# A change to a kernel

A Trainium2 kernel in Tile for eight cores. Each change is traced through the code before it is run; then its result is given, and at the end why.

## The inputs

From the reference program:

~~~python
kernel_name = 'mk_adj_resnorm_d2_adj_r2_251bb5'
~~~

The reference program's inputs, by name, type and shape, before any split over the cores:

~~~text
x: bfloat16 [64, 128, 256]
adj: bfloat16 [64, 128, 128]
L0_gnn_W: bfloat16 [256, 512]
L1_gnn_W1: bfloat16 [512, 256]
L1_gnn_b1: bfloat16 [512]
L1_gnn_gamma: bfloat16 [512]
L1_gnn_beta: bfloat16 [512]
L1_gnn_W2: bfloat16 [256, 512]
L1_gnn_b2: bfloat16 [256]
~~~

## The kernel

This version passes the check below.

~~~python
import concourse.bass as bass
import concourse.tile as tile
from concourse import mybir
from concourse.libnrt import (
    PhysicalAddress,
    get_dma_mask_from_physical,
    logical_to_physical_core_id,
)
BF = mybir.dt.bfloat16
F32 = mybir.dt.float32
ALU = mybir.AluOpType
ACTF = mybir.ActivationFunctionType
AX = mybir.AxisListType
NG = 8
R = 4
GP = 2
P = 128
def input_shard_spec():
    ax = ("core_a", "core_b", "hbm")
    return {"x": (ax, None, None), "adj": (ax, None, None)}
def route(arm):
    rank = arm.logical % 8
    zero = logical_to_physical_core_id(arm.logical - rank, arm.node_id_4, trn_type="TRN2")
    pa = PhysicalAddress.from_phys(zero)
    mask = 0
    if rank:
        mask = get_dma_mask_from_physical(arm.pa.phys, zero)
    return rank, pa, mask
def kernel(tc, ins, outs):
    nc = tc.nc
    x, adj = ins["x"], ins["adj"]
    W, W1, W2 = ins["L0_gnn_W"], ins["L1_gnn_W1"], ins["L1_gnn_W2"]
    b1, gam, bet, b2 = ins["L1_gnn_b1"], ins["L1_gnn_gamma"], ins["L1_gnn_beta"], ins["L1_gnn_b2"]
    out = outs[0]
    V, S, T, G = nc.vector, nc.scalar, nc.tensor, nc.gpsimd
    PO, AC = "pool", "act"
    with (
        tc.sbuf_pool(name="const", bufs=1) as cp,
        tc.sbuf_pool(name="work", bufs=2) as wp,
        tc.psum_pool(name="p3", bufs=3) as p3,
        tc.psum_pool(name="p1", bufs=1) as p1,
    ):
        a_sb = cp.tile([P, NG, P], BF, name="a_sb")
        x_sb = cp.tile([P, NG, 256], BF, name="x_sb")
        w_sb = cp.tile([P, 2, 512], BF, name="w_sb")
        w1_sb = cp.tile([P, 4, 256], BF, name="w1_sb")
        w2_sb = cp.tile([P, 2, 512], BF, name="w2_sb")
        rows = cp.tile([1, 3, 512], BF, name="rows")
        pr = cp.tile([P, NG, P], BF, name="pr")
        qb2 = cp.tile([P, 256], BF, name="qb2")
        ones = cp.tile([P, 256], BF, name="ones")
        V.memset(ones[:], 1.0)
        G.memset(qb2[:], 0.0)
        ar = adj[:, :, :].rearrange("g i j -> i g j")
        xr = x[:, :, :].rearrange("g n f -> n g f")
        nc.sync.dma_start(out=a_sb[:, 0:4], in_=ar[:, 0:4])
        nc.scalar.dma_start(out=x_sb[:, 0:2], in_=xr[:, 0:2])
        nc.sync.dma_start(out=w_sb[:], in_=W[:, :].rearrange("(k p) f -> p k f", p=P))
        nc.scalar.dma_start(out=w1_sb[:], in_=W1[:, :].rearrange("(k p) f -> p k f", p=P))
        nc.sync.dma_start(out=a_sb[:, 4:8], in_=ar[:, 4:8])
        nc.scalar.dma_start(out=w2_sb[:], in_=W2[:, :].rearrange("(k p) f -> p k f", p=P))
        nc.sync.dma_start(out=rows[0:1, 0], in_=b1[:].unsqueeze(0))
        nc.sync.dma_start(out=rows[0:1, 1], in_=gam[:].unsqueeze(0))
        nc.sync.dma_start(out=rows[0:1, 2], in_=bet[:].unsqueeze(0))
        nc.sync.dma_start(out=x_sb[:, 2:4], in_=xr[:, 2:4])
        nc.sync.dma_start(out=x_sb[:, 4:8], in_=xr[:, 4:8])
        nc.sync.dma_start(out=qb2[1:2, :], in_=b2[:].unsqueeze(0))
        act0 = cp.tile([P, 1], F32, name="act0")
        S.activation(act0[:], ones[:, 0:1], ACTF.Sqrt)
        eps = cp.tile([P, 1], F32, name="eps")
        V.memset(eps[:], 1e-5)
        ident = cp.tile([P, P], BF, name="ident")
        G.memset(ident[:], 0.0)
        G.affine_select(out=ident[:], in_=ident[:], compare_op=ALU.not_equal, fill=1.0,
                        base=0, pattern=[[-1, P]], channel_multiplier=1)
        rhs = cp.tile([P, NG, 2, P], BF, name="rhs")
        G.tensor_copy(rhs[:, :, 0], ident[:].unsqueeze(1).broadcast_to([P, NG, P]))
        hhb = [cp.tile([P, 4, GP, 130], BF, name=f"hh{i}") for i in range(3)]
        for t_ in hhb:
            V.memset(t_[:, :, :, 128:129], 1.0 / 512)
        V.memset(pr[:], 0.0)
        G.memset(pr[0:2], 1.0)
        def ps(tag, shape, dt=F32):
            return (p3 if tag == "a" else p1).tile(shape, dt, tag=tag, name="ps_" + tag)
        def warm(n):
            w_ = ps("st", [P, 256])
            for _ in range(n):
                T.matmul(w_[:], ones[:, 0:P], ones[:], start=True, stop=True)
        def bc(ap, k):
            return ap.unsqueeze(2).broadcast_to([P, 4, k])
        h = cp.tile([P, NG, P], BF, name="h")
        hT = cp.tile([P, NG, P], BF, name="hTm")
        hTB = cp.tile([P, NG, P], BF, name="hTB")
        hTD = cp.tile([P, NG, P], BF, name="hTD")
        pT = cp.tile([P, NG, P], BF, name="pT")
        D_ = [dict(), dict()]
        def n_deg(q):
            gs = slice(q * 4, q * 4 + 4)
            D_[q]["deg"] = deg = cp.tile([P, 4], F32, name=f"deg{q}")
            V.tensor_reduce(deg[:], a_sb[:, gs], axis=AX.X, op=ALU.add)
            V.tensor_scalar(h[:, gs], a_sb[:, gs], 0.0, None, ALU.not_equal)
            V.tensor_scalar_max(deg[:], deg[:], 1e-6)
            V.reciprocal(deg[:], deg[:])
        def n_an(q, eng):
            deg = D_[q]["deg"]
            D_[q]["an"] = an = cp.tile([P, 4, P], BF, name=f"an{q}")
            if eng == PO:
                G.tensor_tensor(an[:], a_sb[:, q * 4:q * 4 + 4], bc(deg[:], P), ALU.mult)
            else:
                for g in range(4):
                    V.tensor_scalar_mul(an[:, g], a_sb[:, q * 4 + g], deg[:, g:g + 1])
        def n_tr(q, tag):
            an = D_[q]["an"]
            tp = ps(tag, [P, 4, P], BF)
            for g in range(4):
                T.transpose(tp[:, g], an[:, g], ident[:])
            S.copy(rhs[:, q * 4:q * 4 + 4, 1], tp[:])
        def c_w(q, tag):
            D_[q]["sp"] = sp = ps(tag, [P, 32])
            for g in range(4):
                T.matmul(sp[:, g:g + 1], a_sb[0:1, q * 4 + g, :], ones[0:1, 0:1], start=True, stop=True)
            D_[q]["wc"] = wcol = cp.tile([P, 4], BF, name=f"wcol{q}")
            V.tensor_copy(wcol[:], sp[:, 0:4])
            V.tensor_scalar(hT[:, q * 4:q * 4 + 4], rhs[:, q * 4:q * 4 + 4, 1], 0.0, None, ALU.not_equal)
        def c_d(q):
            sp, wcol = D_[q]["sp"], D_[q]["wc"]
            for g in range(4):
                T.matmul(sp[:, 16 + g:17 + g], h[:, q * 4 + g], ones[:, 0:1], start=True, stop=True)
                T.matmul(sp[:, 20 + g:21 + g], hT[:, q * 4 + g], wcol[:, g:g + 1], start=True, stop=True)
            d = sp[:, 16:24]
            dm = cp.tile([P, 8], F32, name=f"dm{q}")
            V.tensor_scalar_max(dm[:], d, 1e-30)
            V.reciprocal(dm[:], dm[:])
            D_[q]["dr"] = dr = cp.tile([P, 8], F32, name=f"dr{q}")
            V.scalar_tensor_tensor(dr[:], d, 0.0, dm[:], ALU.is_gt, ALU.mult)
            gs = slice(q * 4, q * 4 + 4)
            G.tensor_tensor(hTB[:, gs], hT[:, gs], bc(dr[:, 0:4], P), ALU.mult)
        def c_h(q, eng, tag):
            dr = D_[q]["dr"]
            gs = slice(q * 4, q * 4 + 4)
            hD = cp.tile([P, 4, P], BF, name=f"hD{q}")
            if eng == PO:
                G.tensor_tensor(hD[:], h[:, gs], bc(dr[:, 4:8], P), ALU.mult)
            else:
                for g in range(4):
                    V.tensor_scalar_mul(hD[:, g], h[:, q * 4 + g], dr[:, 4 + g:5 + g])
            D_[q]["tp2"] = tp2 = ps(tag, [P, 4, P], BF)
            for g in range(4):
                T.transpose(tp2[:, g], hD[:, g], ident[:])
            S.copy(hTD[:, gs], tp2[:])
        def c_p(q, tag):
            pps = ps(tag, [P, 4, P])
            for g in range(4):
                T.matmul(pps[:, g], hTB[:, q * 4 + g], hTD[:, q * 4 + g], start=True, stop=True)
            S.copy(pT[:, q * 4:q * 4 + 4], pps[:])
        def c_r(q, tag):
            rps = ps(tag, [1, 512])
            T.matmul(rps[:], ones[:, 0:1], pT[:, q * 4:q * 4 + 4], start=True, stop=True)
            S.copy(pr[0:1, q * 4:q * 4 + 4], rps[:])
        wT = cp.tile([P, 4, 256], BF, name="wT")
        w1T = cp.tile([P, 2, 512], BF, name="w1T")
        w2T = cp.tile([P, 4, 256], BF, name="w2T")
        w2cT = cp.tile([P, 4, 256], BF, name="w2cT")
        cols = cp.tile([P, 12], F32, name="cols")
        colb = cp.tile([P, 8], BF, name="colb")
        m1 = cp.tile([P, 4], F32, name="m1")
        m1b = cp.tile([P, 4], BF, name="m1b")
        def prep_w(half, tag):
            tp = ps(tag, [P, 2, 2, P], BF)
            for k in range(2):
                for o in range(2):
                    kk = 2 * half + k
                    T.transpose(tp[:, k, o], w_sb[:, o, kk * P:(kk + 1) * P], ident[:])
            S.copy(wT[:, 2 * half:2 * half + 2], tp[:])
        def prep_m1():
            V.tensor_reduce(m1[:], w1_sb[:], axis=AX.X, op=ALU.add)
            V.tensor_scalar(m1b[:], m1[:], -1.0 / 256, None, ALU.mult)
        def prep_w1(k, tag, eng):
            tp = ps(tag, [P, 4, P])
            for j in range(4):
                T.matmul(tp[:, j], w1_sb[:, j, k * P:(k + 1) * P], ident[:], start=True, stop=False)
                T.matmul(tp[:, j], m1b[:, j:j + 1].broadcast_to([P, P]), ident[:], start=False, stop=True)
            if eng == AC:
                S.copy(w1T[:, k], tp[:])
            else:
                V.tensor_copy(w1T[:, k], tp[:])
        def prep_cols(tag):
            sp = ps(tag, [P, 32])
            for k in range(3):
                for j in range(4):
                    T.matmul(sp[:, 4 * k + j:4 * k + j + 1], rows[0:1, k, j * P:(j + 1) * P], ones[0:1, 0:1],
                             start=True, stop=True)
            V.tensor_copy(cols[:], sp[:, 0:12])
            V.tensor_scalar(colb[:, 0:4], cols[:, 4:8], 1.0 / 512, None, ALU.mult)
            V.tensor_copy(colb[:, 4:8], cols[:, 8:12])
        def prep_w2a(tag):
            tp = ps(tag, [P, 4, 2, P], BF)
            for j in range(4):
                for o in range(2):
                    T.transpose(tp[:, j, o], w2_sb[:, o, j * P:(j + 1) * P], ident[:])
            S.copy(w2T[:], tp[:])
        def prep_w2b(tag, tag2):
            mps = ps(tag, [P, 256])
            for j in range(4):
                T.matmul(mps[:], colb[:, j:j + 1].broadcast_to([P, P]), w2T[:, j], start=(j == 0), stop=(j == 3))
            qps = ps(tag2, [1, 256])
            for j in range(4):
                T.matmul(qps[:], colb[:, 4 + j:5 + j], w2T[:, j], start=(j == 0), stop=(j == 3))
            S.copy(qb2[0:1, :], qps[:])
            for j in range(4):
                V.scalar_tensor_tensor(w2cT[:, j], w2T[:, j], cols[:, 4 + j:5 + j], mps[:], ALU.mult, ALU.subtract)
        mine = cp.tile([P, R, GP * 256], BF, name="mine")
        recv = cp.tile([P, 7, R, GP * 256], BF, name="recv")
        st_ = [dict() for _ in range(R)]
        def A(r):
            d = st_[r]
            d["catT"] = catT = wp.tile([P, GP, 2, 2, P], BF, name="catT")
            for i in range(GP):
                g = r * GP + i
                c_ = ps("a", [P, 2, 256])
                for k in range(2):
                    T.matmul(c_[:, k], x_sb[:, g, k * P:(k + 1) * P], rhs[:, g], start=True, stop=True)
                S.copy(catT[:, i], c_[:])
        def B(r):
            d = st_[r]
            catT = d["catT"]
            o_ = ps("b", [P, GP, 256])
            for i in range(GP):
                for c in range(4):
                    T.matmul(o_[:, i], catT[:, i, c % 2, c // 2], wT[:, c], start=(c == 0), stop=(c == 3))
            d["rr"] = rr = wp.tile([P, GP, 256], BF, name="rr")
            V.scalar_tensor_tensor(rr[:], o_[:], 0.0, x_sb[:, r * GP:(r + 1) * GP], ALU.max, ALU.add)
            d["s6"] = wp.tile([P, GP, 6], F32, name="s6")
        def B_bn(r, i):
            V.bn_stats(st_[r]["s6"][:, i], st_[r]["rr"][:, i])
        def B_sq(r):
            d = st_[r]
            mv = wp.tile([P, GP, 2], F32, name="mv")
            for i in range(GP):
                V.bn_aggr(mv[:, i], d["s6"][:, i])
            d["rs"] = rs = wp.tile([P, GP], F32, name="rs")
            S.activation(rs[:], mv[:, :, 1], ACTF.Sqrt, bias=eps[:])
        def B_p(r):
            d = st_[r]
            rs = d["rs"]
            V.reciprocal(rs[:], rs[:])
            d["pT1"] = pT1 = wp.tile([P, GP, P], BF, name="pT1")
            for i in range(GP):
                V.tensor_scalar_mul(pT1[:, i], pT[:, r * GP + i], rs[:, i:i + 1])
            d["dg"] = dg = wp.tile([P, GP, P], BF, name="dg")
            for i in range(GP):
                G.tensor_scalar(dg[:, i], ident[:], rs[:, i:i + 1], 2.0, ALU.mult, ALU.mult)
        def C(r):
            d = st_[r]
            u_ = ps("c", [P, 2, GP, P])
            for i in range(GP):
                for k in range(2):
                    T.matmul(u_[:, k, i], d["rr"][:, i, k * P:(k + 1) * P], d["pT1"][:, i], start=True, stop=True)
            d["uT"] = uT = wp.tile([P, 2, GP * P], BF, name="uT")
            S.copy(uT[:], u_[:])
        def Dm(r):
            d = st_[r]
            d["h_"] = []
            for j2 in range(2):
                h_ = ps("a", [P, 2, GP * P])
                for jj in range(2):
                    j = j2 * 2 + jj
                    for k in range(2):
                        T.matmul(h_[:, jj], w1T[:, k, j * P:(j + 1) * P], d["uT"][:, k], start=(k == 0), stop=(k == 1))
                d["h_"].append(h_)
        def De(r, j, eng):
            d = st_[r]
            hh = hhb[r % 3]
            src = d["h_"][j // 2][:, j % 2].rearrange("p (i n) -> p i n", i=GP)
            if eng == AC:
                S.activation(hh[:, j, :, 0:P], src, ACTF.Relu, bias=cols[:, j:j + 1])
            else:
                V.tensor_scalar(hh[:, j, :, 0:P], src, cols[:, j:j + 1], 0.0, ALU.add, ALU.max)
        def E(r):
            d = st_[r]
            hh = hhb[r % 3]
            d["g_"] = g_ = ps("c", [P, GP, 130])
            for i in range(GP):
                for j in range(4):
                    T.matmul(g_[:, i, 0:129], hh[:, j, i, 0:P], hh[:, j, i, 0:129], start=(j == 0), stop=(j == 3))
            d["v_"] = v_ = ps("v", [P, GP, 256])
            for i in range(GP):
                for j in range(4):
                    T.matmul(v_[:, i], hh[:, j, i, 0:P], w2cT[:, j], start=(j == 0), stop=(j == 3))
        def E_s(r):
            d = st_[r]
            g_ = d["g_"]
            s2 = wp.tile([P, GP], F32, name="s2")
            junk = wp.tile([P, GP, P], BF, name="junk")
            for i in range(GP):
                V.scalar_tensor_tensor(junk[:, i], g_[:, i, 0:P], 1.0 / 512, ident[:], ALU.mult, ALU.mult,
                                       accum_out=s2[:, i:i + 1])
            nv = wp.tile([P, GP], F32, name="nv")
            for i in range(GP):
                V.scalar_tensor_tensor(nv[:, i:i + 1], g_[:, i, 128:129], g_[:, i, 128:129], s2[:, i:i + 1],
                                       ALU.mult, ALU.subtract)
            V.tensor_scalar(nv[:], nv[:], -1.0, 0.0, ALU.mult, ALU.max)
            d["rs2"] = rs2 = wp.tile([P, GP], F32, name="rs2")
            S.activation(rs2[:], nv[:], ACTF.Sqrt, bias=eps[:])
        def E_v(r):
            d = st_[r]
            d["v"] = v = wp.tile([P, GP, 256], BF, name="v")
            S.copy(v[:], d["v_"][:])
        def E_p(r):
            d = st_[r]
            rs2 = d["rs2"]
            V.reciprocal(rs2[:], rs2[:])
            d["pT2"] = pT2 = wp.tile([P, GP, P], BF, name="pT2")
            for i in range(GP):
                V.tensor_scalar_mul(pT2[:, i], pT[:, r * GP + i], rs2[:, i:i + 1])
        def F(r):
            d = st_[r]
            d["y_"] = y_ = ps("y", [P, GP, 256])
            for i in range(GP):
                T.matmul(y_[:, i], d["dg"][:, i], d["rr"][:, i], start=True, stop=False)
                T.matmul(y_[:, i], pr[:, r * GP + i], qb2[:], start=False, stop=False)
                T.matmul(y_[:, i], d["pT2"][:, i], d["v"][:, i], start=False, stop=True)
        def F_s(r):
            d = st_[r]
            y_ = d["y_"]
            s6 = wp.tile([P, GP, 6], F32, name="s6f")
            d["mv"] = mv = wp.tile([P, GP, 2], F32, name="mvf")
            for i in range(GP):
                V.bn_stats(s6[:, i], y_[:, i])
            for i in range(GP):
                V.bn_aggr(mv[:, i], s6[:, i])
            d["rf"] = rf = wp.tile([P, GP], F32, name="rf")
            S.activation(rf[:], mv[:, :, 1], ACTF.Sqrt, bias=eps[:])
        def F_n(r):
            d = st_[r]
            rf = d["rf"]
            V.reciprocal(rf[:], rf[:])
            d["nm"] = nm = wp.tile([P, GP], F32, name="nm")
            V.scalar_tensor_tensor(nm[:], d["mv"][:, :, 0], -1.0, rf[:], ALU.mult, ALU.mult)
        def F_o(r):
            d = st_[r]
            for i in range(GP):
                S.activation(mine[:, r, i * 256:(i + 1) * 256], d["y_"][:, i], ACTF.Identity,
                             bias=d["nm"][:, i:i + 1], scale=d["rf"][:, i:i + 1])
        orr = out[:, :, :].rearrange("(s r i) n f -> n s r i f", s=8, r=R)
        ET = mybir.EngineType
        with tc.collective(replica_groups=[list(range(8))], shared_outs=[recv[:]], sems=R) as cc:
            with tc.manual_schedule(engines={ET.PE, ET.Activation, ET.DVE, ET.Pool}):
                warm(16)
                n_deg(0)
                n_an(0, AC)
                prep_w(0, "b")
                n_tr(0, "c")
                prep_w(1, "v")
                n_deg(1)
                A(0)
                c_w(0, "st")
                n_an(1, PO)
                c_d(0)
                B(0)
                c_h(0, AC, "y")
                prep_m1()
                prep_w2a("v")
                c_p(0, "c")
                B_bn(0, 0)
                B_bn(0, 1)
                B_sq(0)
                A(1)
                prep_w1(0, "y", AC)
                prep_w1(1, "st", AC)
                B_p(0)
                prep_cols("st")
                C(0)
                prep_w2b("v", "y")
                n_tr(1, "st")
                for r in range(R):
                    if r > 0:
                        C(r)
                        F(r - 1)
                        F_s(r - 1)
                    if r < R - 1:
                        B(r + 1)
                    if r > 0:
                        F_n(r - 1)
                    Dm(r)
                    De(r, 0, AC)
                    De(r, 1, AC)
                    if r > 0:
                        F_o(r - 1)
                    if r < R - 1:
                        B_bn(r + 1, 0)
                    De(r, 2, "dve")
                    De(r, 3, "dve")
                    if r == 0:
                        c_w(1, "st")
                    if r < R - 1:
                        B_bn(r + 1, 1)
                    if r < R - 2:
                        A(r + 2)
                    E(r)
                    if r < R - 1:
                        B_sq(r + 1)
                    if r == 0:
                        c_d(1)
                    E_s(r)
                    if r < R - 1:
                        B_p(r + 1)
                    E_v(r)
                    E_p(r)
                    if r == 0:
                        c_r(0, "st")
                        c_h(1, PO, "st")
                        c_p(1, "st")
                    if r == 1:
                        c_r(1, "st")
                F(R - 1)
                F_s(R - 1)
                F_n(R - 1)
                F_o(R - 1)
            for arm in tc.SwitchCoreId([mybir.EngineType.Pool, mybir.EngineType.SP], n=256):
                rank, pa, mask = route(arm)
                if rank:
                    for r in range(R):
                        cc.remote_dma(recv[:, rank - 1, r], mine[:, r], remote_sem=cc.sems[r],
                                      pid=pa.pnc, routing_id=pa.rid, dma_engine_mask=mask)
                else:
                    cc.wait_entry_barrier(synchronizes=[])
                    n = 0
                    for k in range(1, 8):
                        src = logical_to_physical_core_id(arm.logical + k, arm.node_id_4, trn_type="TRN2")
                        n += bin(get_dma_mask_from_physical(src, arm.pa.phys)).count("1")
                    for r in range(R):
                        nc.sync.dma_start(out=orr[:, 0, r], in_=mine[:, r].rearrange("p (i f) -> p i f", i=GP))
                        cc.wait_inc(cc.sems[r], n, acquire=[recv[:, :, r]])
                        for i in range(GP):
                            nc.sync.dma_start(out=orr[:, 1:8, r, i], in_=recv[:, :, r, i * 256:(i + 1) * 256])
~~~

## The check

Each version is built for the chip and then run in the instruction-level simulator with its race detector on. The run must end, and the outputs must be finite and agree with the reference within bounds. A version can fail by a data race, a semaphore race, a deadlock, NaN or inf, wrong values, a read of memory that it has not written, or a refusal by the build. The simulator fills memory that was never written with NaN and refuses most reads of bytes that still belong to an earlier tile. Tile gives a tile its slot at its first write; tiles of one tag take their slots in the order in which the code first writes them, while other ready work may be reordered; a deadlock over slots is found when the kernel is built.

## Change 1, to the kernel above

~~~diff
--- before.py
+++ after.py
@@ -12,7 +12,8 @@
 ACTF = mybir.ActivationFunctionType
 AX = mybir.AxisListType
 NG = 8
-R = 4
+ROUNDS = [(0,), (1, 2), (3, 4), (5, 6), (7,)]
+R = len(ROUNDS)
 GP = 2
 P = 128
 def input_shard_spec():
@@ -209,140 +210,169 @@
             S.copy(qb2[0:1, :], qps[:])
             for j in range(4):
                 V.scalar_tensor_tensor(w2cT[:, j], w2T[:, j], cols[:, 4 + j:5 + j], mps[:], ALU.mult, ALU.subtract)
-        mine = cp.tile([P, R, GP * 256], BF, name="mine")
-        recv = cp.tile([P, 7, R, GP * 256], BF, name="recv")
+        mine = cp.tile([P, NG, 256], BF, name="mine")
+        recv = cp.tile([P, 7, NG, 256], BF, name="recv")
         st_ = [dict() for _ in range(R)]
         def A(r):
             d = st_[r]
             d["catT"] = catT = wp.tile([P, GP, 2, 2, P], BF, name="catT")
-            for i in range(GP):
-                g = r * GP + i
+            for i, g in enumerate(ROUNDS[r]):
                 c_ = ps("a", [P, 2, 256])
                 for k in range(2):
                     T.matmul(c_[:, k], x_sb[:, g, k * P:(k + 1) * P], rhs[:, g], start=True, stop=True)
                 S.copy(catT[:, i], c_[:])
         def B(r):
             d = st_[r]
+            gs = ROUNDS[r]
             catT = d["catT"]
             o_ = ps("b", [P, GP, 256])
-            for i in range(GP):
+            for i in range(len(gs)):
                 for c in range(4):
                     T.matmul(o_[:, i], catT[:, i, c % 2, c // 2], wT[:, c], start=(c == 0), stop=(c == 3))
             d["rr"] = rr = wp.tile([P, GP, 256], BF, name="rr")
-            V.scalar_tensor_tensor(rr[:], o_[:], 0.0, x_sb[:, r * GP:(r + 1) * GP], ALU.max, ALU.add)
+            n = len(gs)
+            V.scalar_tensor_tensor(rr[:, 0:n], o_[:, 0:n], 0.0, x_sb[:, gs[0]:gs[0] + n], ALU.max, ALU.add)
             d["s6"] = wp.tile([P, GP, 6], F32, name="s6")
         def B_bn(r, i):
-            V.bn_stats(st_[r]["s6"][:, i], st_[r]["rr"][:, i])
+            if i < len(ROUNDS[r]):
+                V.bn_stats(st_[r]["s6"][:, i], st_[r]["rr"][:, i])
         def B_sq(r):
             d = st_[r]
+            n = len(ROUNDS[r])
             mv = wp.tile([P, GP, 2], F32, name="mv")
-            for i in range(GP):
+            for i in range(n):
                 V.bn_aggr(mv[:, i], d["s6"][:, i])
             d["rs"] = rs = wp.tile([P, GP], F32, name="rs")
-            S.activation(rs[:], mv[:, :, 1], ACTF.Sqrt, bias=eps[:])
-        def B_p(r):
-            d = st_[r]
+            S.activation(rs[:, 0:n], mv[:, 0:n, 1], ACTF.Sqrt, bias=eps[:])
+        def B_p(r, eng=PO):
+            d = st_[r]
+            gs = ROUNDS[r]
+            n = len(gs)
             rs = d["rs"]
-            V.reciprocal(rs[:], rs[:])
+            V.reciprocal(rs[:, 0:n], rs[:, 0:n])
             d["pT1"] = pT1 = wp.tile([P, GP, P], BF, name="pT1")
-            for i in range(GP):
-                V.tensor_scalar_mul(pT1[:, i], pT[:, r * GP + i], rs[:, i:i + 1])
+            for i, g in enumerate(gs):
+                V.tensor_scalar_mul(pT1[:, i], pT[:, g], rs[:, i:i + 1])
             d["dg"] = dg = wp.tile([P, GP, P], BF, name="dg")
-            for i in range(GP):
+            for i in range(n):
                 G.tensor_scalar(dg[:, i], ident[:], rs[:, i:i + 1], 2.0, ALU.mult, ALU.mult)
         def C(r):
             d = st_[r]
+            n = len(ROUNDS[r])
             u_ = ps("c", [P, 2, GP, P])
-            for i in range(GP):
+            for i in range(n):
                 for k in range(2):
                     T.matmul(u_[:, k, i], d["rr"][:, i, k * P:(k + 1) * P], d["pT1"][:, i], start=True, stop=True)
-            d["uT"] = uT = wp.tile([P, 2, GP * P], BF, name="uT")
-            S.copy(uT[:], u_[:])
+            d["uT"] = uT = wp.tile([P, 2, GP, P], BF, name="uT")
+            S.copy(uT[:, :, 0:n], u_[:, :, 0:n])
         def Dm(r):
             d = st_[r]
+            n = len(ROUNDS[r])
             d["h_"] = []
             for j2 in range(2):
-                h_ = ps("a", [P, 2, GP * P])
+                h_ = ps("a", [P, 2, GP, P])
                 for jj in range(2):
                     j = j2 * 2 + jj
                     for k in range(2):
-                        T.matmul(h_[:, jj], w1T[:, k, j * P:(j + 1) * P], d["uT"][:, k], start=(k == 0), stop=(k == 1))
+                        T.matmul(h_[:, jj, 0:n], w1T[:, k, j * P:(j + 1) * P], d["uT"][:, k, 0:n],
+                                 start=(k == 0), stop=(k == 1))
                 d["h_"].append(h_)
         def De(r, j, eng):
             d = st_[r]
-            hh = hhb[r % 3]
-            src = d["h_"][j // 2][:, j % 2].rearrange("p (i n) -> p i n", i=GP)
+            n = len(ROUNDS[r])
+            o, i = hhb[r % 3][:, j, 0:n, 0:P], d["h_"][j // 2][:, j % 2, 0:n]
             if eng == AC:
-                S.activation(hh[:, j, :, 0:P], src, ACTF.Relu, bias=cols[:, j:j + 1])
+                S.activation(o, i, ACTF.Relu, bias=cols[:, j:j + 1])
             else:
-                V.tensor_scalar(hh[:, j, :, 0:P], src, cols[:, j:j + 1], 0.0, ALU.add, ALU.max)
+                V.tensor_scalar(o, i, cols[:, j:j + 1], 0.0, ALU.add, ALU.max)
         def E(r):
             d = st_[r]
+            n = len(ROUNDS[r])
             hh = hhb[r % 3]
             d["g_"] = g_ = ps("c", [P, GP, 130])
-            for i in range(GP):
+            d["v_"] = v_ = ps("v", [P, GP, 256])
+            def mv(i, j):
+                T.matmul(v_[:, i], hh[:, j, i, 0:P], w2cT[:, j], start=(j == 0), stop=(j == 3))
+            for j in range(4):
+                for i in range(n):
+                    T.matmul(g_[:, i, 0:129], hh[:, j, i, 0:P], hh[:, j, i, 0:129],
+                                 start=(j == 0 and i == 0), stop=(j == 3 and i == n - 1))
+                if j < 2:
+                    mv(0, j)
+            mv(0, 2)
+            mv(0, 3)
+            if n > 1:
                 for j in range(4):
-                    T.matmul(g_[:, i, 0:129], hh[:, j, i, 0:P], hh[:, j, i, 0:129], start=(j == 0), stop=(j == 3))
-            d["v_"] = v_ = ps("v", [P, GP, 256])
-            for i in range(GP):
-                for j in range(4):
-                    T.matmul(v_[:, i], hh[:, j, i, 0:P], w2cT[:, j], start=(j == 0), stop=(j == 3))
+                    mv(1, j)
+        def E_g(r, i):
+            d = st_[r]
+            if i == 0:
+                d["s2"] = wp.tile([P, GP], F32, name="s2")
+                d["junk"] = wp.tile([P, GP, P], BF, name="junk")
+            if i < len(ROUNDS[r]):
+                V.scalar_tensor_tensor(d["junk"][:, i], d["g_"][:, i, 0:P], 1.0 / 512, ident[:], ALU.mult, ALU.mult,
+                                       accum_out=d["s2"][:, i:i + 1])
         def E_s(r):
             d = st_[r]
-            g_ = d["g_"]
-            s2 = wp.tile([P, GP], F32, name="s2")
-            junk = wp.tile([P, GP, P], BF, name="junk")
-            for i in range(GP):
-                V.scalar_tensor_tensor(junk[:, i], g_[:, i, 0:P], 1.0 / 512, ident[:], ALU.mult, ALU.mult,
-                                       accum_out=s2[:, i:i + 1])
+            n = len(ROUNDS[r])
+            g_, s2 = d["g_"], d["s2"]
             nv = wp.tile([P, GP], F32, name="nv")
-            for i in range(GP):
+            for i in range(n):
                 V.scalar_tensor_tensor(nv[:, i:i + 1], g_[:, i, 128:129], g_[:, i, 128:129], s2[:, i:i + 1],
                                        ALU.mult, ALU.subtract)
-            V.tensor_scalar(nv[:], nv[:], -1.0, 0.0, ALU.mult, ALU.max)
+            V.tensor_scalar(nv[:, 0:n], nv[:, 0:n], -1.0, 0.0, ALU.mult, ALU.max)
             d["rs2"] = rs2 = wp.tile([P, GP], F32, name="rs2")
-            S.activation(rs2[:], nv[:], ACTF.Sqrt, bias=eps[:])
+            S.activation(rs2[:, 0:n], nv[:, 0:n], ACTF.Sqrt, bias=eps[:])
         def E_v(r):
             d = st_[r]
+            n = len(ROUNDS[r])
             d["v"] = v = wp.tile([P, GP, 256], BF, name="v")
-            S.copy(v[:], d["v_"][:])
+            S.copy(v[:, 0:n], d["v_"][:, 0:n])
         def E_p(r):
             d = st_[r]
+            gs = ROUNDS[r]
+            n = len(gs)
             rs2 = d["rs2"]
-            V.reciprocal(rs2[:], rs2[:])
+            V.reciprocal(rs2[:, 0:n], rs2[:, 0:n])
             d["pT2"] = pT2 = wp.tile([P, GP, P], BF, name="pT2")
-            for i in range(GP):
-                V.tensor_scalar_mul(pT2[:, i], pT[:, r * GP + i], rs2[:, i:i + 1])
+            for i, g in enumerate(gs):
+                V.tensor_scalar_mul(pT2[:, i], pT[:, g], rs2[:, i:i + 1])
+        def F0(r):
+            d = st_[r]
+            d["y_"] = y_ = ps("y", [P, GP, 256])
+            for i, g in enumerate(ROUNDS[r]):
+                T.matmul(y_[:, i], d["dg"][:, i], d["rr"][:, i], start=(i == 0), stop=False)
+                T.matmul(y_[:, i], pr[:, g], qb2[:], start=False, stop=False)
         def F(r):
             d = st_[r]
-            d["y_"] = y_ = ps("y", [P, GP, 256])
-            for i in range(GP):
-                T.matmul(y_[:, i], d["dg"][:, i], d["rr"][:, i], start=True, stop=False)
-                T.matmul(y_[:, i], pr[:, r * GP + i], qb2[:], start=False, stop=False)
-                T.matmul(y_[:, i], d["pT2"][:, i], d["v"][:, i], start=False, stop=True)
+            n = len(ROUNDS[r])
+            for i in range(n):
+                T.matmul(d["y_"][:, i], d["pT2"][:, i], d["v"][:, i], start=False, stop=(i == n - 1))
         def F_s(r):
             d = st_[r]
+            n = len(ROUNDS[r])
             y_ = d["y_"]
             s6 = wp.tile([P, GP, 6], F32, name="s6f")
             d["mv"] = mv = wp.tile([P, GP, 2], F32, name="mvf")
-            for i in range(GP):
+            for i in range(n):
                 V.bn_stats(s6[:, i], y_[:, i])
-            for i in range(GP):
+            for i in range(n):
                 V.bn_aggr(mv[:, i], s6[:, i])
             d["rf"] = rf = wp.tile([P, GP], F32, name="rf")
-            S.activation(rf[:], mv[:, :, 1], ACTF.Sqrt, bias=eps[:])
+            S.activation(rf[:, 0:n], mv[:, 0:n, 1], ACTF.Sqrt, bias=eps[:])
         def F_n(r):
             d = st_[r]
+            n = len(ROUNDS[r])
             rf = d["rf"]
-            V.reciprocal(rf[:], rf[:])
+            V.reciprocal(rf[:, 0:n], rf[:, 0:n])
             d["nm"] = nm = wp.tile([P, GP], F32, name="nm")
-            V.scalar_tensor_tensor(nm[:], d["mv"][:, :, 0], -1.0, rf[:], ALU.mult, ALU.mult)
+            V.scalar_tensor_tensor(nm[:, 0:n], d["mv"][:, 0:n, 0], -1.0, rf[:, 0:n], ALU.mult, ALU.mult)
         def F_o(r):
             d = st_[r]
-            for i in range(GP):
-                S.activation(mine[:, r, i * 256:(i + 1) * 256], d["y_"][:, i], ACTF.Identity,
+            for i, g in enumerate(ROUNDS[r]):
+                S.activation(mine[:, g], d["y_"][:, i], ACTF.Identity,
                              bias=d["nm"][:, i:i + 1], scale=d["rf"][:, i:i + 1])
-        orr = out[:, :, :].rearrange("(s r i) n f -> n s r i f", s=8, r=R)
+        orr = out[:, :, :].rearrange("(s g) n f -> n s g f", s=8)
         ET = mybir.EngineType
         with tc.collective(replica_groups=[list(range(8))], shared_outs=[recv[:]], sems=R) as cc:
             with tc.manual_schedule(engines={ET.PE, ET.Activation, ET.DVE, ET.Pool}):
@@ -352,27 +382,26 @@
                 prep_w(0, "b")
                 n_tr(0, "c")
                 prep_w(1, "v")
-                n_deg(1)
+                prep_m1()
                 A(0)
                 c_w(0, "st")
-                n_an(1, PO)
+                prep_w1(0, "y", AC)
                 c_d(0)
                 B(0)
-                c_h(0, AC, "y")
-                prep_m1()
-                prep_w2a("v")
-                c_p(0, "c")
+                c_h(0, AC, "c")
+                prep_w1(1, "v", AC)
                 B_bn(0, 0)
-                B_bn(0, 1)
                 B_sq(0)
-                A(1)
-                prep_w1(0, "y", AC)
-                prep_w1(1, "st", AC)
+                c_p(0, "st")
+                prep_w2a("y")
                 B_p(0)
+                n_deg(1)
                 prep_cols("st")
                 C(0)
+                A(1)
+                n_an(1, PO)
                 prep_w2b("v", "y")
-                n_tr(1, "st")
+                c_r(0, "st")
                 for r in range(R):
                     if r > 0:
                         C(r)
@@ -385,33 +414,35 @@
                     Dm(r)
                     De(r, 0, AC)
                     De(r, 1, AC)
+                    if r == 0:
+                        n_tr(1, "st")
+                    if r < R - 1:
+                        B_bn(r + 1, 0)
+                    De(r, 2, AC)
+                    De(r, 3, "dve")
                     if r > 0:
                         F_o(r - 1)
                     if r < R - 1:
-                        B_bn(r + 1, 0)
-                    De(r, 2, "dve")
-                    De(r, 3, "dve")
-                    if r == 0:
-                        c_w(1, "st")
-                    if r < R - 1:
                         B_bn(r + 1, 1)
+                    F0(r)
                     if r < R - 2:
                         A(r + 2)
                     E(r)
                     if r < R - 1:
                         B_sq(r + 1)
-                    if r == 0:
-                        c_d(1)
-                    E_s(r)
+                    E_g(r, 0)
                     if r < R - 1:
                         B_p(r + 1)
+                    E_g(r, 1)
+                    E_s(r)
                     E_v(r)
                     E_p(r)
                     if r == 0:
-                        c_r(0, "st")
+                        c_w(1, "st")
+                        c_d(1)
+                    if r == 1:
                         c_h(1, PO, "st")
                         c_p(1, "st")
-                    if r == 1:
                         c_r(1, "st")
                 F(R - 1)
                 F_s(R - 1)
@@ -420,8 +451,9 @@
             for arm in tc.SwitchCoreId([mybir.EngineType.Pool, mybir.EngineType.SP], n=256):
                 rank, pa, mask = route(arm)
                 if rank:
-                    for r in range(R):
-                        cc.remote_dma(recv[:, rank - 1, r], mine[:, r], remote_sem=cc.sems[r],
+                    for r, gs in enumerate(ROUNDS):
+                        sl = slice(gs[0], gs[-1] + 1)
+                        cc.remote_dma(recv[:, rank - 1, sl], mine[:, sl], remote_sem=cc.sems[r],
                                       pid=pa.pnc, routing_id=pa.rid, dma_engine_mask=mask)
                 else:
                     cc.wait_entry_barrier(synchronizes=[])
@@ -429,8 +461,9 @@
                     for k in range(1, 8):
                         src = logical_to_physical_core_id(arm.logical + k, arm.node_id_4, trn_type="TRN2")
                         n += bin(get_dma_mask_from_physical(src, arm.pa.phys)).count("1")
-                    for r in range(R):
-                        nc.sync.dma_start(out=orr[:, 0, r], in_=mine[:, r].rearrange("p (i f) -> p i f", i=GP))
-                        cc.wait_inc(cc.sems[r], n, acquire=[recv[:, :, r]])
-                        for i in range(GP):
-                            nc.sync.dma_start(out=orr[:, 1:8, r, i], in_=recv[:, :, r, i * 256:(i + 1) * 256])
+                    for r, gs in enumerate(ROUNDS):
+                        sl = slice(gs[0], gs[-1] + 1)
+                        nc.sync.dma_start(out=orr[:, 0, sl], in_=mine[:, sl])
+                        cc.wait_inc(cc.sems[r], n, acquire=[recv[:, :, sl]])
+                        for g in gs:
+                            nc.sync.dma_start(out=orr[:, 1:8, g], in_=recv[:, :, g])
~~~

### Trace

1. The hunks in order.
   - Constants: `ROUNDS = [(0,), (1, 2), (3, 4), (5, 6), (7,)]`, `R = 5`.
   - Round functions: `mine` and `recv` are indexed by group. A to F_o take `n = len(ROUNDS[r])` and slice `0:n`. `uT` and `h_` gain an axis. E interleaves groups in tags "c" and "v". E_s is split into E_g and E_s, and F into F0 and F (tag "y").
   - Prologue: `prep_m1`, `prep_w1`, `c_p(0)`, `n_deg(1)`, `n_an(1)` and `c_r(0)` move, with other tags among "y", "c", "v", "st".
   - Loop: `n_tr(1)` moves into trip 0, `c_w(1)` and `c_d(1)` to the end of trip 0, `c_h(1)` and `c_p(1)` to the end of trip 1. F_o moves after De, and De 2 goes to ACT.
   - Transfers: slices `sl` over groups, five semaphores.

2. Sizes and indices. `mine` is 8·256 BF, 4096 bytes per partition, as 4·512 was. `recv` is 7·8·256, the same total as 7·4·512. PSUM tags are a×3, st, b, c, v, y: eight banks, unchanged. Round slices are 0:1, 1:3, 3:5, 5:7, 7:8, which cover the eight groups once.

3. Accumulation in E. `start=(j == 0 and i == 0)` sets `first_mm` only on the first write of `g_`. Could the second group's first matmul, without it, add to old data? The Trainium skill's PSUM page says `first_mm` clears the bits over the whole 2 KiB bank in the written quadrants, and that a matmul without it overwrites where the bit is clear. `g_[:, 1, 0:129]` covers fp32 columns 130..258, disjoint from 0..128, so trip j=0, i=1 overwrites and j=1..3 add. `v_` lies in its own bank. `mv(0, 0..3)` is complete before `mv(1, 0)` restarts with start=True, and the clear touches bits rather than data. Both sums are right.

4. F0 and F. For i=0, `dg` starts the bank and `pr` adds. For i=1, `dg` has start=False onto cleared bits and overwrites, then `pr` adds. F adds `pT2` onto both. Does another "y" tile come between F0(r) and F(r)? F0(r) stands after F_o(r-1), the last reader of the older `y_`. F(r) and F_s(r) come in trip r+1 before F0(r+1), and F(4) follows the loop. The prologue's "y" users (`prep_w1(0)`, `prep_w2a`, `qps`) are all evacuated earlier. No slot cycle.

5. Other PSUM tags.
   - "st": `c_w(0)` is held until `c_d(0)` with only `prep_w1(0, "y")` and A(0) between. Then `c_p(0)`, `prep_cols`, `c_r(0)`, `n_tr(1)`, `c_w(1)`/`c_d(1)`, `c_h(1)`, `c_p(1)`, `c_r(1)` follow, each read out before the next.
   - "c": `n_tr(0)`, `c_h(0)`, then C(r) and E(r) alternate, with `u_` copied in C and `g_` last read in E_s.
   - "v": `prep_w(1)`, `prep_w1(1)`, `mps`, then `v_` with E_v as reader.
   - "a": two `h_` per trip and one `c_` per group over three slots. Their readers De and `S.copy` precede the write that needs the slot.

6. Partial rounds, n=1 in rounds 0 and 4. B writes `rr[:, 0:n]`, B_bn and E_g skip i=1, and Sqrt, reciprocal, E_v, De and C all use `0:n`. `hh` column 128 comes from the memset `t_[:, :, :, 128:129]`. No read of an unwritten second group is found here.

7. Prologue reads. `prep_w1(0)` reads `m1b`, and `prep_m1()` now stands before A(0). `prep_w2b` needs `colb` and `w2T`, from `prep_cols` and `prep_w2a`. B_p(0) reads `pT[:, 0]`, written by `c_p(0, "st")` two calls earlier. `c_r(0, "st")` fills `pr[0:1, 0:4]` before F0(0). All are written first.

8. The second half, groups 4 to 7, against the new rounds. Group 4 is now in round 2, with group 3.
   - A(2) runs in trip 0 and reads `rhs[:, 4]`. `n_tr(1, "st")` is issued earlier in trip 0, after De(0, 1), with `n_an(1, PO)` before the loop. Satisfied.
   - `pT[:, 4]` has one writer, `S.copy(pT[:, q * 4:q * 4 + 4], pps[:])` in `c_p(1, "st")`. Its first reader is `V.tensor_scalar_mul(pT1[:, i], pT[:, g], rs[:, i:i + 1])` in B_p(2).

9. Which comes first? `B_p(r + 1)` is called in trip r, so B_p(2) is called in trip r=1, right after `E_g(r, 0)`. There gs=(3, 4), and the i=1 pass reads `pT[:, 4]`. `c_h(1, PO, "st")` and `c_p(1, "st")` stand under `if r == 1:` at the end of the same trip, after E_g(1, 1), E_s, E_v and E_p. The code reads `pT[:, 4]` before any write of it.

10. Could something supply these bytes anyway? `pT` is `cp.tile([P, NG, P], BF, name="pT")` with no memset. `c_p(0)` writes only `pT[:, 0:4]`. Could the schedule move the write ahead? The block is `tc.manual_schedule` over PE, ACT, DVE and Pool, and Tile derives dependencies from traced order. The later copy into `pT[:, 4:8]` is therefore a write after a read and waits for B_p(2). No order puts the write first. In the old code `c_p(1)` ended trip 0, ahead of B_p(2) in trip 1; the diff postpones it by one trip.

11. How it shows. The DVE multiply reads never-written SBUF, filled with NaN. If execution went on, `pT1[:, 1]` would be NaN, then C(2), `uT` and group 4's output. The read itself is the first event. Tile orders the later write behind it, so this is not a race.

12. Other consumers of half 1. `pr[:, 4]` in F0(2), trip 2, follows `c_r(1)` at the end of trip 1. E_p(2) in trip 2 reads `pT[:, 4]` after `c_p(1)`. B_p(3) is in trip 2. Only B_p(2) is early.

13. Transfers. `sems=R` makes five semaphores, each given one remote DMA per sender, so `n` still counts one increment set per semaphore. `orr[:, 0, sl]` and `mine[:, sl]` have equal shapes, as do `orr[:, 1:8, g]` and `recv[:, :, g]`.

14. Weighing. One fault was found, certain on every schedule: B_p(2) in trip 1 reads `pT[:, 4]`, which `c_p(1, "st")` writes only later. The forecast is a read of never-written memory. Its second possible label is the NaN that the read yields.

Verdict before the run: it reads memory that it has not written, or goes out of bounds (chance of passing: 3 in 100).

### Result

The version read memory that it had not written, or went out of bounds.

~~~text
concourse.bass_interp.WorkerFailure: Worker process crashed during simulation: 1 (exit code 1), 2 (exit code 1), 3 (exit code 1), 4 (exit code 1), 5 (exit code 1), 6 (exit code 1), 7 (exit code 1), 8 (exit code 1)
Worker 1 raised RuntimeError: Attempt to read data for sbuf tensor pT_152 (id: 26) accessed memory that's uninitialized
(The other workers' errors are in this exception's `raised`, and on stderr.)
~~~

## Trying a fix

Step 9 found it: the message's `pT_152`, an SBUF tensor reported by worker 1, fits the early read of `pT[:, 4]` in B_p(2). The repair must run `c_h(1)` and `c_p(1)` before that call.

~~~diff
--- before.py
+++ after.py
@@ -432,4 +432,7 @@
                         B_sq(r + 1)
                     E_g(r, 0)
+                    if r == 1:
+                        c_h(1, PO, "st")
+                        c_p(1, "st")
                     if r < R - 1:
                         B_p(r + 1)
@@ -442,6 +445,4 @@
                         c_d(1)
                     if r == 1:
-                        c_h(1, PO, "st")
-                        c_p(1, "st")
                         c_r(1, "st")
                 F(R - 1)
~~~

`c_p(1, "st")` now writes `pT[:, 4:8]` before B_p(2) reads group 4, and its inputs come from `c_d(1)` in trip 0. The "st" order stays c_d, c_h, c_p, c_r, with each tile read out before the next. The Pool, PE and ACT work waits only on earlier calls, so no cycle arises, and no space is added. The remaining risk is a second fault in the five transfers or shared-bank sums that the first stop hid. Chance of passing: 87 in 100.

The patched version passed the check.

The run confirms that running `c_h(1, PO, "st")` and `c_p(1, "st")` ahead of `B_p(2)` cures the fault, and the check found no second one; the patched version was not run on a chip. The two ACT copies now precede E_s and E_v of trip 1. The end of trip 0, after `c_d(1)`, is another place (not run). The forecast's "its inputs come from `c_d(1)`" holds for `hTB` only: `hTD` comes from `c_h(1)`.

## Why change 1 failed

The rule, from the check's text, is that a version can fail by a read of memory that it has not written. Before the change, `c_p(1, "st")` at the end of trip 0 filled groups 4 to 7 ahead of `B_p(2)` in trip 1. On a chip too, the later copy cannot supply the earlier read, so `pT1[:, 1]` of round 2, and with it group 4's output, would be computed from leftover SBUF bytes (not run).

The trace in hindsight. The forecast was right. Steps 8 and 9 decided it, by placing group 4 in round 2 and `B_p(2)` ahead of `c_p(1, "st")`; step 10 showed that no other write fills `pT[:, 4]`. Step 5 is false at "only `prep_w1(0, "y")` and A(0) between": A(0) is called before `c_w(0, "st")`, so only `prep_w1(0, "y", AC)` stands between `c_w(0, "st")` and `c_d(0)`. Its account of "st" also leaves out `warm`, whose tile no engine reads. Step 1 is too wide at "A to F_o take `n = len(ROUNDS[r])`": A, F0 and F_o loop over `enumerate(ROUNDS[r])` and take no `n`. Neither changes the verdict. The result settles step 14's "second possible label": the simulator stopped at the read itself, before any NaN was reported. The patched version's pass agrees with step 12, that only `B_p(2)` is early.

To carry over. When work is regrouped into uneven rounds and a producer's call is moved in the same change, list for each group the trip of its first read and check that the producing call stands earlier in the traced order, including reads issued one round ahead such as `B_p(r + 1)`.
